# Turning the expert gates to feature-major layout on the vector engine instead of the tensor engine, with a constant block for the ungated rows

A Trainium2 kernel in raw Bass, reviewed for correctness before it was run.

## The reference

~~~python
import numpy as np
import jax
import jax.numpy as jnp
def _softmax(x, axis=-1):
    return jax.nn.softmax(x, axis=axis)
def _gelu(x):
    return jax.nn.gelu(x, approximate=True)
def _silu(x):
    return jax.nn.silu(x)
def _sigmoid(x):
    return jax.nn.sigmoid(x)
def _layernorm(x, axis=-1, eps=1e-05):
    m = jnp.mean(x, axis=axis, keepdims=True)
    v = jnp.var(x, axis=axis, keepdims=True)
    return (x - m) / jnp.sqrt(v + eps)
def _scatter_add(tgt, idx, src, axis=0):
    return tgt.at[idx].add(src)
def _segment_sum(src, seg, n):
    return jax.ops.segment_sum(src, seg, n)
kernel_name = 'mk_adaln_ffn_d1_seqx_r4_fa577a'
def setup_inputs(seed: int=0):
    np.random.seed(seed)
    _w = jnp.asarray
    def _rec_inputs():
        import jax
        import jax.numpy as jnp
        _rk = jax.random.key(seed)
        x = -8.015e-05 + 0.9999 * jax.random.normal(jax.random.fold_in(_rk, 1), (64, 64, 512), jnp.float32)
        _lenS = 64 - jax.random.randint(jax.random.fold_in(_rk, 7), (64,), 0, max(1, 64 // 4) + 1, jnp.int32)
        _lenS2 = 64 - jax.random.randint(jax.random.fold_in(_rk, 8), (64,), 0, max(1, 64 // 4) + 1, jnp.int32)
        cond_1024 = 0.00191187 + 0.999416 * jax.random.normal(jax.random.fold_in(_rk, 11), (64, 256), jnp.float32)
        return (x, cond_1024)
    x, cond_1024 = _rec_inputs()
    def _L0_cond_setup():
        import jax, jax.numpy as jnp
        import numpy as np
        B, N, V_DIM, Q_DIM = (64, 100, 512, 256)
        key = jax.random.key(seed)
        k1, k2, k3, k4 = jax.random.split(key, 4)
        v = jax.random.normal(k1, (B, N, V_DIM), dtype=jnp.float32)
        q = jax.random.normal(k2, (B, Q_DIM), dtype=jnp.float32)
        W3 = jax.random.normal(k3, (Q_DIM, V_DIM), dtype=jnp.float32) * (1.0 / np.sqrt(Q_DIM))
        b3 = jnp.zeros((V_DIM,), dtype=jnp.float32)
        W2 = jax.random.normal(k4, (V_DIM, V_DIM), dtype=jnp.float32) * (1.0 / np.sqrt(V_DIM))
        b2 = jnp.zeros((V_DIM,), dtype=jnp.float32)
        return {'v': v, 'q': q, 'W3': W3, 'b3': b3, 'W2': W2, 'b2': b2}
    _L0_cond_all = _L0_cond_setup()
    _L0_cond_in = {k: v for k, v in _L0_cond_all.items() if k in ('W3', 'b3', 'W2', 'b2')}
    del _L0_cond_all
    def _L0_ffn_setup():
        import jax, jax.numpy as jnp
        import numpy as np
        B, S, D, E, R, TOP_K = (4, 1024, 512, 6, 16, 2)
        key = jax.random.key(seed)
        ks = jax.random.split(key, 9)
        scale = 0.02
        return {'x': jax.random.normal(ks[0], (B, S, D), dtype=jnp.float32), 'W_base': jax.random.normal(ks[1], (D, D), dtype=jnp.float32) * scale, 'b_base': jax.random.normal(ks[2], (D,), dtype=jnp.float32) * scale, 'A_s': jax.random.normal(ks[3], (D, R), dtype=jnp.float32) * scale, 'B_s': jax.random.normal(ks[4], (R, D), dtype=jnp.float32) * scale, 'A_r': jax.random.normal(ks[5], (E, D, R), dtype=jnp.float32) * scale, 'B_r': jax.random.normal(ks[6], (E, R, D), dtype=jnp.float32) * scale, 'W_router': jax.random.normal(ks[7], (D, E), dtype=jnp.float32) * scale, 'b_router': jax.random.normal(ks[8], (E,), dtype=jnp.float32) * scale}
    _L0_ffn_all = _L0_ffn_setup()
    _L0_ffn_in = {k: v for k, v in _L0_ffn_all.items() if k in ('W_base', 'b_base', 'A_s', 'B_s', 'A_r', 'B_r', 'W_router', 'b_router')}
    del _L0_ffn_all
    return {'x': x, 'cond_1024': cond_1024, 'L0_cond_W3': _L0_cond_in['W3'], 'L0_cond_b3': _L0_cond_in['b3'], 'L0_cond_W2': _L0_cond_in['W2'], 'L0_cond_b2': _L0_cond_in['b2'], 'L0_ffn_W_base': _L0_ffn_in['W_base'], 'L0_ffn_b_base': _L0_ffn_in['b_base'], 'L0_ffn_A_s': _L0_ffn_in['A_s'], 'L0_ffn_B_s': _L0_ffn_in['B_s'], 'L0_ffn_A_r': _L0_ffn_in['A_r'], 'L0_ffn_B_r': _L0_ffn_in['B_r'], 'L0_ffn_W_router': _L0_ffn_in['W_router'], 'L0_ffn_b_router': _L0_ffn_in['b_router']}
def reference(x, cond_1024, L0_cond_W3, L0_cond_b3, L0_cond_W2, L0_cond_b2, L0_ffn_W_base, L0_ffn_b_base, L0_ffn_A_s, L0_ffn_B_s, L0_ffn_A_r, L0_ffn_B_r, L0_ffn_W_router, L0_ffn_b_router):
    import jax
    import jax.numpy as jnp
    def _L0_cond_ref(v, q, W3, b3, W2, b2):
        import jax, jax.numpy as jnp
        import numpy as np
        B, N, V_DIM, Q_DIM = (64, 100, 512, 256)
        q_emb = jax.nn.relu(q @ W3 + b3)
        n = v.shape[1]
        v_sum = jnp.sum(v, axis=1, keepdims=True)
        x = (n * v + v_sum) * q_emb[:, None, :]
        return jax.nn.relu(x @ W2 + b2)
    def _L0_ffn_ref(x, W_base, b_base, A_s, B_s, A_r, B_r, W_router, b_router):
        import jax, jax.numpy as jnp
        import numpy as np
        B, S, D, E, R, TOP_K = (4, 1024, 512, 6, 16, 2)
        base_out = jax.lax.stop_gradient(jnp.einsum('bsd,df->bsf', x, W_base) + b_base)
        shared_out = jnp.einsum('bsr,rf->bsf', jnp.einsum('bsd,dr->bsr', x, A_s), B_s)
        gates = jax.nn.softmax(jnp.einsum('bsd,de->bse', x, W_router) + b_router, axis=-1)
        topk_w, topk_i = jax.lax.top_k(gates, TOP_K)
        w_per_e = jnp.sum(topk_w[..., None] * jax.nn.one_hot(topk_i, E, dtype=x.dtype), axis=2)
        h = jnp.einsum('bsd,edr->bser', x, A_r)
        hw = h * w_per_e[..., None]
        routed_out = jnp.einsum('bser,erf->bsf', hw, B_r)
        return base_out + shared_out + routed_out
    x = x + _L0_ffn_ref(_L0_cond_ref(x, cond_1024, L0_cond_W3, L0_cond_b3, L0_cond_W2, L0_cond_b2), L0_ffn_W_base, L0_ffn_b_base, L0_ffn_A_s, L0_ffn_B_s, L0_ffn_A_r, L0_ffn_B_r, L0_ffn_W_router, L0_ffn_b_router)
    return x
_drawn_inputs = setup_inputs
def setup_inputs(seed=0):
    import zlib
    import numpy as np
    out = dict(_drawn_inputs(seed))
    spreads = {'L0_cond_b3': (0.0, 0.1), 'L0_cond_b2': (0.0, 2.0)}
    factors = {'L0_ffn_b_base': 42.225, 'L0_ffn_b_router': 200.0}
    for name, (base, spread) in spreads.items():
        noise = np.random.default_rng([zlib.crc32(name.encode()), seed]).standard_normal(out[name].shape)
        drawn = base * np.exp(spread * noise) if base else spread * noise
        out[name] = jnp.asarray(drawn.astype(out[name].dtype))
    for name, factor in factors.items():
        out[name] = (out[name] * factor).astype(out[name].dtype)
    return out
~~~

## The kernel before

This version passed the check below.

~~~python
import concourse.bass as bass
from concourse import mybir
from contextlib import ExitStack
def adaln_ffn(nc, x, cond, W3, b3, W2, b2, W_base, b_base, A_s, B_s, A_r, B_r, W_router, b_router, out):
    F32 = mybir.dt.float32
    F32R = mybir.dt.float32r
    ALU = mybir.AluOpType
    ACT = mybir.ActivationFunctionType
    AX = mybir.AxisListType
    P = 128
    B, N, D = x.shape
    Q = cond.shape[1]
    E, _, R = A_r.shape
    KC = D // P
    QC = Q // P
    TG = 512
    TT = TG // P
    BG = TG // N
    NG = B * N // TG
    S = 32
    NQ = P // S
    ONE = E
    SH = 16
    RO = 32
    WARM_LOAD, WARM_COPY, WARM_SPLIT = 12, 6, 3
    assert ONE < SH and SH + R <= RO and RO + E * R == P and TT == KC and NG % 2 == 0
    x_groups = x.rearrange("b n d -> (b n) d").rearrange("(g t p) d -> g p t d", t=TT, p=P)
    x_quarters = x.rearrange("b n d -> (b n) d").rearrange("(g b i) (q f) -> g q i b f", b=TG // S, i=S, q=NQ)
    out_groups = out.rearrange("b n d -> (b n) d").rearrange("(g t p) d -> g p t d", t=TT, p=P)
    ctx = ExitStack()
    with ctx:
        def sb(name, shape, dt=F32):
            return ctx.enter_context(nc.sbuf_tensor(name, shape, dt))
        def bank(name):
            return ctx.enter_context(nc.psum_tensor(name, [P, 512], F32))
        def sem(name):
            return ctx.enter_context(nc.semaphore(name))
        x_nat = [sb(f"x_nat{i}", [P, TT, D]) for i in range(2)]
        x_quart = [sb(f"x_quart{i}", [P, TG // S, KC * S]) for i in range(2)]
        xT = [sb(f"xT{i}", [P, TG]) for i in range(2)]
        out_nat = [sb(f"out_nat{i}", [P, TT, D]) for i in range(2)]
        vsum = [sb(f"vsum{i}", [P, BG]) for i in range(2)]
        x1_sum = sb("x1_sum", [P, KC, TG])
        x1_full = sb("x1_full", [P, KC, TG])
        x1_hi = [sb(f"x1_hi{i}", [P, KC, TG], F32R) for i in range(2)]
        x1_lo = [sb(f"x1_lo{i}", [P, KC, TG], F32R) for i in range(2)]
        y_full = [sb(f"y_full{i}", [P, TG]) for i in range(2)]
        y_hi = sb("y_hi", [P, KC, TG], F32R)
        y_lo = sb("y_lo", [P, KC, TG], F32R)
        h_sb = sb("h_sb", [P, TG])
        h_head = sb("h_head", [P, P])
        h_nat = sb("h_nat", [P, TT, S])
        gate_logits = h_nat[:, :, 0:E]
        hw_full = sb("hw_full", [P, TG])
        hw_hi = sb("hw_hi", [P, TG], F32R)
        hw_lo = sb("hw_lo", [P, TG], F32R)
        W2_f = sb("W2_f", [P, KC, D])
        Wb_f = sb("Wb_f", [P, KC, D])
        Wd_f = sb("Wd_f", [P, KC, P])
        Wu_f = sb("Wu_f", [P, D])
        W2_hi = sb("W2_hi", [P, KC, D], F32R)
        W2_lo = sb("W2_lo", [P, KC, D], F32R)
        Wb_hi = sb("Wb_hi", [P, KC, D], F32R)
        Wb_lo = sb("Wb_lo", [P, KC, D], F32R)
        Wd_hi = sb("Wd_hi", [P, KC, P], F32R)
        Wd_lo = sb("Wd_lo", [P, KC, P], F32R)
        Wu_hi = sb("Wu_hi", [P, D], F32R)
        Wu_lo = sb("Wu_lo", [P, D], F32R)
        idle = sb("idle", [P, 512], mybir.dt.bfloat16)
        W3_sb = sb("W3_sb", [P, QC, D])
        cond_sb = sb("cond_sb", [B, Q])
        condT = sb("condT", [P, QC, B])
        qT = sb("qT", [P, KC, B])
        b3_sb = sb("b3_sb", [P, KC])
        b2_sb = sb("b2_sb", [P, KC])
        h_bias = sb("h_bias", [P, 1])
        ident = sb("ident", [P, P])
        earlier = sb("earlier", [P, E, E])
        lmax = sb("lmax", [P, TT])
        logit = sb("logit", [P, TT, E])
        diff = sb("diff", [P, TT, E, E])
        tie = sb("tie", [P, TT, E, E])
        beats = sb("beats", [P, TT, E, E])
        rank = sb("rank", [P, TT, E])
        expo = sb("expo", [P, TT, E])
        expo_top = sb("expo_top", [P, TT, E])
        den = sb("den", [P, TT])
        rden = sb("rden", [P, TT])
        w_nat = sb("w_nat", [P, TT, P])
        m2_ps = [bank(f"m2_ps{t}") for t in range(TT)]
        m1_ps = [bank("m1_ps0"), bank("m1_ps1"), m2_ps[0], m2_ps[1]]
        hT = bank("hT")
        gate_ps = bank("gate_ps")
        q_ps = [hT, gate_ps, m2_ps[2], m2_ps[3]]
        x_loaded = [sem(f"x_loaded{i}") for i in range(2)]
        quart_loaded = [sem(f"quart_loaded{i}") for i in range(2)]
        stored = [sem(f"stored{i}") for i in range(2)]
        cond_loaded, W3_loaded, b3_loaded, b2_loaded = sem("cond_loaded"), sem("W3_loaded"), sem("b3_loaded"), sem("b2_loaded")
        W2_loaded = [sem(f"W2_loaded{c}") for c in range(KC)]
        Wb_loaded, Wd_loaded, Wu_loaded = sem("Wb_loaded"), sem("Wd_loaded"), sem("Wu_loaded")
        bias_loaded = sem("bias_loaded")
        idle_ready = sem("idle_ready")
        zeroed, ident_ready, const_ready = sem("zeroed"), sem("ident_ready"), sem("const_ready")
        bias_ready = sem("bias_ready")
        condT_done, condT_copied, q_done, qT_ready = sem("condT_done"), sem("condT_copied"), sem("q_done"), sem("qT_ready")
        W_hi_ready = sem("W_hi_ready")
        W2_lo_ready, Wb_lo_ready, Wd_lo_ready, Wu_lo_ready = sem("W2_lo_ready"), sem("Wb_lo_ready"), sem("Wd_lo_ready"), sem("Wu_lo_ready")
        xT_ready, vsum_ready, x1_sum_ready, x1_full_ready = sem("xT_ready"), sem("vsum_ready"), sem("x1_sum_ready"), sem("x1_full_ready")
        x1_hi_ready, x1_lo_ready = sem("x1_hi_ready"), sem("x1_lo_ready")
        m1_done, y_full_ready, y_hi_ready, y_lo_ready = sem("m1_done"), sem("y_full_ready"), sem("y_hi_ready"), sem("y_lo_ready")
        h_done, h_ready = sem("h_done"), sem("h_ready")
        h_head_ready, logit_ready, expo_ready, gate_step = sem("h_head_ready"), sem("logit_ready"), sem("expo_ready"), sem("gate_step")
        w_ready, wT_done = sem("w_ready"), sem("wT_done")
        hw_ready, hw_hi_ready, hw_lo_ready = sem("hw_ready"), sem("hw_hi_ready"), sem("hw_lo_ready")
        m2_done, out_ready = sem("m2_done"), sem("out_ready")
        GATE_STEPS = 9
        block = ctx.enter_context(nc.Block())
        def per_batch(ap):
            return ap.rearrange("p (b n) -> p b n", n=N)
        def nth(g, par, unit):
            return (g - par) * (unit // 2) + unit
        def steps(eng, step):
            step(0, 0, first=True, last=False)
            with eng.Fori(0, (NG - 2) // 2) as pair:
                for half in range(2):
                    step(pair * 2 + (1 + half), (1 + half) % 2, first=False, last=False)
            step(NG - 1, (NG - 1) % 2, first=False, last=True)
        @block.sync
        def _(sp):
            def at(groups, g):
                if isinstance(g, int):
                    return groups[g]
                view = groups[bass.ds(g, 1)]
                return view.rearrange("a p t d -> (a p) t d") if len(view.shape) == 4 else \
                    view.rearrange("a q p t d -> (a q) p t d")
            def load_quarters(g, par):
                quarters = at(x_quarters, g)
                for q in range(NQ):
                    sp.dma_start(x_quart[par][q * S:(q + 1) * S, :, :], quarters[q]).then_inc(quart_loaded[par], 16)
            load_quarters(0, 0)
            sp.dma_start(cond_sb[:, :], cond).then_inc(cond_loaded, 16)
            sp.dma_start(W3_sb[:, :, :], W3.rearrange("(k p) d -> p k d", p=P)).then_inc(W3_loaded, 16)
            for c in range(KC):
                sp.dma_start(W2_f[:, c, :], W2.rearrange("(p c) n -> p c n", c=KC)[:, c, :]).then_inc(W2_loaded[c], 16)
            sp.dma_start(b2_sb[:, :], b2.rearrange("(k p) -> p k", p=P), allow_slow_non_contiguous=True).then_inc(b2_loaded, 16)
            sp.wait_ge(zeroed, 4)
            sp.dma_start(Wd_f[:, :, 0:E], W_router.rearrange("(k p) e -> p k e", p=P)).then_inc(Wd_loaded, 16)
            sp.dma_start(Wd_f[:, :, SH:SH + R], A_s.rearrange("(k p) r -> p k r", p=P)).then_inc(Wd_loaded, 16)
            for k in range(KC):
                sp.dma_start(Wd_f[:, k, RO:P].rearrange("p (e r) -> p e r", r=R),
                             A_r[:, k * P:(k + 1) * P, :].rearrange("e p r -> p e r")).then_inc(Wd_loaded, 16)
            sp.dma_start(Wb_f[:, :, :], W_base.rearrange("(k p) d -> p k d", p=P)).then_inc(Wb_loaded, 16)
            load_quarters(1, 1)
            sp.dma_start(Wu_f[ONE:ONE + 1, :], b_base.rearrange("(a d) -> a d", a=1)).then_inc(Wu_loaded, 16)
            sp.dma_start(Wu_f[SH:SH + R, :], B_s).then_inc(Wu_loaded, 16)
            sp.dma_start(Wu_f[RO:P, :], B_r.rearrange("e r d -> (e r) d")).then_inc(Wu_loaded, 16)
            sp.dma_start(x_nat[0][:, :, :], x_groups[0]).then_inc(x_loaded[0], 16)
            def store(g, par):
                for t in range(TT):
                    sp.wait_ge(out_ready, TT * g + t + 1)
                    sp.dma_start(at(out_groups, g)[:, t, :], out_nat[par][:, t, :]).then_inc(stored[par], 16)
            def step(g, par, first=False):
                if not (isinstance(g, int) and g + 2 >= NG):
                    sp.wait_ge(xT_ready, KC * g + KC)
                    load_quarters(g + 2, par)
                if not first:
                    store(g - 1, 1 - par)
                if not (isinstance(g, int) and g + 1 >= NG):
                    sp.dma_start(x_nat[1 - par][:, :, :], at(x_groups, g + 1)).then_inc(x_loaded[1 - par], 16)
            step(0, 0, first=True)
            with sp.Fori(0, (NG - 4) // 2) as pair:
                for half in range(2):
                    step(pair * 2 + (1 + half), (1 + half) % 2)
            for g in range(NG - 3, NG):
                step(g, g % 2)
            store(NG - 1, (NG - 1) % 2)
            for par in range(2):
                sp.wait_ge(stored[par], 16 * TT * (NG // 2))
        @block.gpsimd
        def _(pool):
            nc.gpsimd.memset(ident[:, :], 0.0).then_inc(zeroed, 1)
            nc.gpsimd.memset(earlier[:, :, :], 1.0).then_inc(zeroed, 1)
            nc.gpsimd.memset(Wd_f[:, :, :], 0.0).then_inc(zeroed, 1)
            nc.gpsimd.memset(Wu_f[:, :], 0.0).then_inc(zeroed, 1)
            pool.wait_ge(zeroed, 2)
            nc.gpsimd.affine_select(out=ident[:, :], in_=ident[:, :], compare_op=ALU.not_equal, fill=1.0,
                                    base=0, pattern=[[-1, P]], channel_multiplier=1).then_inc(ident_ready, 1)
            nc.gpsimd.affine_select(out=earlier[:, :, :], in_=earlier[:, :, :], compare_op=ALU.is_gt, fill=0.0,
                                    base=0, pattern=[[1, E], [-1, E]], channel_multiplier=0).then_inc(const_ready, 1)
            nc.gpsimd.memset(w_nat[:, :, 0:RO], 0.0).then_inc(zeroed, 1)
            pool.wait_ge(zeroed, 5)
            nc.gpsimd.memset(w_nat[:, :, ONE:ONE + 1], 1.0).then_inc(const_ready, 1)
            nc.gpsimd.memset(w_nat[:, :, SH:SH + R], 1.0).then_inc(const_ready, 1)
            def scale(g, c):
                n = KC * g + c
                pool.wait_ge(x1_sum_ready, n + 1)
                if not (isinstance(g, int) and g == 0):
                    pool.wait_ge(x1_lo_ready, n + 1 - KC)
                nc.gpsimd.tensor_tensor(per_batch(x1_full[:, c, :]), per_batch(x1_sum[:, c, :]),
                                        qT[:, c, bass.ds(BG * g, BG)].unsqueeze(2).to_broadcast([P, BG, N]),
                                        ALU.mult).then_inc(x1_full_ready, 1)
            def W_rest(lo, full, hi, n, ready):
                pool.wait_ge(W_hi_ready, n)
                nc.gpsimd.tensor_tensor(lo, full, hi.bitcast(F32), ALU.subtract).then_inc(ready, 1)
            for c in range(KC):
                if c:
                    pool.wait_ge(qT_ready, c + 1)
                    scale(0, c)
                W_rest(W2_lo[:, c, :], W2_f[:, c, :], W2_hi[:, c, :], c + 1, W2_lo_ready)
            W_rest(Wd_lo[:, :, :], Wd_f[:, :, :], Wd_hi[:, :, :], KC + 1, Wd_lo_ready)
            for k in range(KC):
                W_rest(Wb_lo[:, k, :], Wb_f[:, k, :], Wb_hi[:, k, :], KC + 2 + k, Wb_lo_ready)
            scale(1, 0)
            scale(1, 1)
            W_rest(Wu_lo[:, :], Wu_f[:, :], Wu_hi[:, :], 2 * KC + 2, Wu_lo_ready)
            for c in range(2, KC):
                scale(1, c)
            with pool.Fori(2, NG) as g:
                for c in range(KC):
                    scale(g, c)
        @block.scalar
        def _(act):
            act.dma_start(b3_sb[:, :], b3.rearrange("(p c) -> p c", c=KC)).then_inc(b3_loaded, 16)
            act.wait_ge(ident_ready, 1)
            nc.scalar.activation(h_bias[:, :], ident[:, ONE:ONE + 1], ACT.Copy).then_inc(bias_ready, 1)
            act.wait_ge(bias_ready, 1)
            act.dma_start(h_bias[0:E, :], b_router.rearrange("(e a) -> e a", a=1)).then_inc(bias_loaded, 16)
            def x1_split(g, par, c):
                act.wait_ge(x1_full_ready, KC * g + c + 1)
                nc.scalar.activation(x1_hi[par][:, c, :], x1_full[:, c, :], ACT.Copy).then_inc(x1_hi_ready, 1)
            def relu(g, m, first):
                n = KC * g + m
                act.wait_ge(m1_done, n + 1)
                if not (first and m < 2):
                    act.wait_ge(y_lo_ready, n - 1)
                nc.scalar.activation(y_full[m % 2][:, :], m1_ps[m][:, :], ACT.Relu,
                                     bias=b2_sb[:, m:m + 1]).then_inc(y_full_ready, 1)
                nc.scalar.activation(y_hi[:, m, :], m1_ps[m][:, :], ACT.Relu,
                                     bias=b2_sb[:, m:m + 1]).then_inc(y_hi_ready, 1)
            act.wait_ge(condT_done, 1)
            nc.scalar.activation(condT[:, :, :], hT[:, 0:QC * B].rearrange("p (k b) -> p k b", b=B), ACT.Copy).then_inc(condT_copied, 1)
            act.wait_ge(b3_loaded, 16)
            for c in range(KC):
                act.wait_ge(q_done, c + 1)
                nc.scalar.activation(qT[:, c, :], q_ps[c][:, 0:B], ACT.Relu,
                                     bias=b3_sb[:, c:c + 1]).then_inc(qT_ready, 1)
                if c:
                    x1_split(0, 0, c - 1)
                act.wait_ge(W2_loaded[c], 16)
                nc.scalar.activation(W2_hi[:, c, :], W2_f[:, c, :], ACT.Copy).then_inc(W_hi_ready, 1)
            act.wait_ge(Wd_loaded, 16 * (2 + KC))
            nc.scalar.activation(Wd_hi[:, :, :], Wd_f[:, :, :], ACT.Copy).then_inc(W_hi_ready, 1)
            act.wait_ge(Wb_loaded, 16)
            for k in range(KC):
                if k == KC // 2:
                    x1_split(0, 0, KC - 1)
                nc.scalar.activation(Wb_hi[:, k, :], Wb_f[:, k, :], ACT.Copy).then_inc(W_hi_ready, 1)
            act.wait_ge(b2_loaded, 16)
            act.wait_ge(bias_loaded, 16)
            def step(g, par, first, last):
                def split(c):
                    if not last:
                        x1_split(g + 1, 1 - par, c)
                for m in range(KC):
                    relu(g, m, first)
                    if not first and m:
                        split(m - 1)
                if first:
                    act.wait_ge(Wu_loaded, 48)
                    nc.scalar.activation(Wu_hi[:, :], Wu_f[:, :], ACT.Copy).then_inc(W_hi_ready, 1)
                act.wait_ge(h_done, g + 1)
                if not first:
                    act.wait_ge(logit_ready, g)
                for q in range(NQ):
                    nc.scalar.activation(h_head[q * S:(q + 1) * S, :], hT[0:S, q * P:(q + 1) * P], ACT.Identity,
                                         bias=h_bias[0:S, 0:1]).then_inc(h_head_ready, 1)
                if not first:
                    act.wait_ge(hw_ready, g)
                nc.scalar.activation(h_sb[:, :], hT[:, :], ACT.Identity, bias=h_bias[:, 0:1]).then_inc(h_ready, 1)
                if first:
                    split(0)
                    split(1)
                act.wait_ge(logit_ready, g + 1)
                nc.scalar.activation(expo[:, :, :], logit[:, :, :], ACT.Exp).then_inc(expo_ready, 1)
                if first:
                    split(2)
                split(3)
                act.wait_ge(hw_ready, g + 1)
                nc.scalar.activation(hw_hi[:, :], hw_full[:, :], ACT.Copy).then_inc(hw_hi_ready, 1)
            steps(act, step)
        @block.vector
        def _(dve):
            nc.vector.memset(idle[:, :], 0.0).then_inc(idle_ready, 1)
            def turn_x(g, par, c):
                if c == 0:
                    dve.wait_ge(quart_loaded[par], nth(g, par, 16 * NQ))
                nc.vector.transpose(xT[c % 2][:, :], x_quart[par][:, :, :].rearrange("p b (i c) -> p c b i", c=KC)[:, c]).then_inc(xT_ready, 1)
            def sum_x(g, c):
                dve.wait_ge(xT_ready, KC * g + c + 1)
                nc.vector.tensor_reduce(vsum[c % 2][:, :], per_batch(xT[c % 2][:, :]), AX.X,
                                        ALU.add).then_inc(vsum_ready, 1)
            def add_sum(g, c):
                n = KC * g + c
                dve.wait_ge(vsum_ready, n + 1)
                if not (isinstance(g, int) and g == 0):
                    dve.wait_ge(x1_full_ready, n + 1 - KC)
                nc.vector.scalar_tensor_tensor(
                    out=per_batch(x1_sum[:, c, :]), in0=per_batch(xT[c % 2][:, :]), scalar=float(N),
                    in1=vsum[c % 2][:, :].unsqueeze(2).to_broadcast([P, BG, N]),
                    op0=ALU.mult, op1=ALU.add).then_inc(x1_sum_ready, 1)
            def x1_sums(g, par, c):
                turn_x(g, par, c)
                sum_x(g, c)
                add_sum(g, c)
            def x1_rest(g, par, c):
                dve.wait_ge(x1_hi_ready, KC * g + c + 1)
                nc.vector.tensor_tensor(x1_lo[par][:, c, :], x1_full[:, c, :],
                                        x1_hi[par][:, c, :].bitcast(F32), ALU.subtract).then_inc(x1_lo_ready, 1)
            def y_rest(g, m):
                dve.wait_ge(y_hi_ready, KC * g + m + 1)
                nc.vector.tensor_tensor(y_lo[:, m, :], y_full[m % 2][:, :],
                                        y_hi[:, m, :].bitcast(F32), ALU.subtract).then_inc(y_lo_ready, 1)
            x1_sums(0, 0, 0)
            turn_x(0, 0, 1)
            sum_x(0, 1)
            dve.wait_ge(x1_sum_ready, 1)
            dve.wait_ge(qT_ready, 1)
            nc.vector.tensor_tensor(per_batch(x1_full[:, 0, :]), per_batch(x1_sum[:, 0, :]),
                                    qT[:, 0, 0:BG].unsqueeze(2).to_broadcast([P, BG, N]),
                                    ALU.mult).then_inc(x1_full_ready, 1)
            add_sum(0, 1)
            x1_rest(0, 0, 0)
            for c in range(2, KC):
                x1_sums(0, 0, c)
                x1_rest(0, 0, c - 1)
            x1_rest(0, 0, KC - 1)
            dve.wait_ge(const_ready, 3)
            def rank_experts(g):
                done = GATE_STEPS * g
                dve.wait_ge(h_head_ready, NQ * (g + 1))
                nc.vector.transpose(h_nat[:, :, :], h_head[:, :].rearrange("p (b i) -> p b i", i=S)).then_inc(gate_step, 1)
                dve.wait_ge(gate_step, done + 1)
                nc.vector.tensor_reduce(lmax[:, :], gate_logits, AX.X, ALU.max).then_inc(gate_step, 1)
                dve.wait_ge(gate_step, done + 2)
                nc.vector.tensor_tensor(logit[:, :, :], gate_logits,
                                        lmax[:, :].unsqueeze(2).to_broadcast([P, TT, E]),
                                        ALU.subtract).then_inc(logit_ready, 1)
                dve.wait_ge(logit_ready, g + 1)
                nc.vector.tensor_tensor(diff[:, :, :, :],
                                        logit[:, :, :].unsqueeze(2).to_broadcast([P, TT, E, E]),
                                        logit[:, :, :].unsqueeze(3).to_broadcast([P, TT, E, E]),
                                        ALU.subtract).then_inc(gate_step, 1)
                dve.wait_ge(gate_step, done + 3)
                flat = "p t e j -> p t (e j)"
                nc.vector.scalar_tensor_tensor(
                    out=tie[:, :, :, :].rearrange(flat), in0=diff[:, :, :, :].rearrange(flat), scalar=0.0,
                    in1=earlier[:, :, :].rearrange("p e j -> p (e j)").unsqueeze(1).to_broadcast([P, TT, E * E]),
                    op0=ALU.is_ge, op1=ALU.mult).then_inc(gate_step, 1)
                dve.wait_ge(gate_step, done + 4)
                nc.vector.scalar_tensor_tensor(
                    out=beats[:, :, :, :].rearrange(flat), in0=diff[:, :, :, :].rearrange(flat), scalar=0.0,
                    in1=tie[:, :, :, :].rearrange(flat), op0=ALU.is_gt, op1=ALU.max).then_inc(gate_step, 1)
                dve.wait_ge(gate_step, done + 5)
                nc.vector.tensor_reduce(rank[:, :, :], beats[:, :, :, :], AX.X, ALU.add).then_inc(gate_step, 1)
            def gates(g, first):
                done = GATE_STEPS * g
                dve.wait_ge(expo_ready, g + 1)
                nc.vector.tensor_reduce(den[:, :], expo[:, :, :], AX.X, ALU.add).then_inc(gate_step, 1)
                dve.wait_ge(gate_step, done + 7)
                nc.vector.scalar_tensor_tensor(out=expo_top[:, :, :], in0=rank[:, :, :], scalar=1.5,
                                               in1=expo[:, :, :], op0=ALU.is_lt, op1=ALU.mult).then_inc(gate_step, 1)
                nc.vector.reciprocal(rden[:, :], den[:, :]).then_inc(gate_step, 1)
                dve.wait_ge(gate_step, done + 9)
                if not first:
                    dve.wait_ge(wT_done, g)
                nc.vector.tensor_tensor(w_nat[:, :, RO:P].rearrange("p t (e r) -> p t e r", r=R),
                                        expo_top[:, :, :].unsqueeze(3).to_broadcast([P, TT, E, R]),
                                        rden[:, :].unsqueeze(2).unsqueeze(3).to_broadcast([P, TT, E, R]),
                                        ALU.mult).then_inc(w_ready, 1)
            def add_x(g, par, tiles):
                for t in tiles:
                    if t == 0:
                        if not (isinstance(g, int) and g < 2):
                            dve.wait_ge(stored[par], (g - par) * (8 * TT))
                        dve.wait_ge(x_loaded[par], nth(g, par, 16))
                    dve.wait_ge(m2_done, TT * g + t + 1)
                    nc.vector.tensor_tensor(out_nat[par][:, t, :], m2_ps[t][:, :], x_nat[par][:, t, :],
                                            ALU.add).then_inc(out_ready, 1)
            def step(g, par, first, last):
                def sums(c):
                    if not last:
                        x1_sums(g + 1, 1 - par, c)
                def rest(c):
                    if not last:
                        x1_rest(g + 1, 1 - par, c)
                if first:
                    sums(0)
                    y_rest(g, 0)
                    turn_x(1, 1, 1)
                    y_rest(g, 1)
                    sum_x(1, 1)
                    y_rest(g, 2)
                    add_sum(1, 1)
                    y_rest(g, 3)
                    sums(2)
                else:
                    add_x(g - 1, 1 - par, [0])
                    y_rest(g, 0)
                    add_x(g - 1, 1 - par, [1, 2, 3])
                    sums(0)
                    sums(1)
                    y_rest(g, 1)
                    rest(0)
                    y_rest(g, 2)
                    sums(2)
                    y_rest(g, 3)
                    rest(1)
                    sums(3)
                rank_experts(g)
                gates(g, first)
                if first:
                    rest(0)
                    sums(3)
                    rest(1)
                rest(2)
                if not first:
                    rest(3)
                dve.wait_ge(wT_done, g + 1)
                if not first:
                    dve.wait_ge(hw_hi_ready, g)
                dve.wait_ge(h_ready, g + 1)
                nc.vector.tensor_tensor(hw_full[:, :], h_sb[:, :], gate_ps[:, :], ALU.mult).then_inc(hw_ready, 1)
                if first:
                    rest(3)
                dve.wait_ge(hw_hi_ready, g + 1)
                nc.vector.tensor_tensor(hw_lo[:, :], hw_full[:, :], hw_hi[:, :].bitcast(F32),
                                        ALU.subtract).then_inc(hw_lo_ready, 1)
            step(0, 0, first=True, last=False)
            step(1, 1, first=False, last=False)
            step(2, 0, first=False, last=False)
            with dve.Fori(0, (NG - 4) // 2) as pair:
                for half in range(2):
                    step(pair * 2 + (3 + half), (1 + half) % 2, first=False, last=False)
            step(NG - 1, 1, first=False, last=True)
            add_x(NG - 1, (NG - 1) % 2, range(TT))
        @block.tensor
        def _(pe):
            def keep_warm(n):
                for _ in range(n):
                    nc.tensor.matmul(m2_ps[0][:, :], idle[:, 0:P], idle[:, :], start=True, stop=True)
            pe.wait_ge(idle_ready, 1)
            keep_warm(WARM_LOAD)
            pe.wait_ge(ident_ready, 1)
            pe.wait_ge(cond_loaded, 16)
            for k in range(QC):
                last = nc.tensor.transpose(hT[:, k * B:(k + 1) * B], cond_sb[:, k * P:(k + 1) * P], ident[0:B, 0:B])
            last.then_inc(condT_done, 1)
            keep_warm(WARM_COPY)
            def product(psum, terms, start, stop):
                for i, (lhsT, rhs) in enumerate(terms):
                    mm = nc.tensor.matmul(psum, lhsT, rhs, start=start and i == 0,
                                          stop=stop and i == len(terms) - 1)
                return mm
            def m1(g, par, m):
                cols = slice(m * P, (m + 1) * P)
                if m >= 2:
                    pe.wait_ge(out_ready, TT * (g - 1) + m - 1)
                for k in range(KC):
                    if m == 0:
                        pe.wait_ge(x1_lo_ready, KC * g + k + 1)
                    mm = product(m1_ps[m][:, :], [(W2_hi[:, k, cols], x1_hi[par][:, k, :]),
                                                 (W2_hi[:, k, cols], x1_lo[par][:, k, :]),
                                                 (W2_lo[:, k, cols], x1_hi[par][:, k, :])], k == 0, k == KC - 1)
                mm.then_inc(m1_done, 1)
            def m1_first():
                def chunk(m, k, W, x1):
                    return nc.tensor.matmul(m1_ps[m][:, :], W[:, k, m * P:(m + 1) * P], x1[0][:, k, :],
                                            start=k == 0 and W is W2_hi and x1 is x1_hi,
                                            stop=k == KC - 1 and x1 is x1_lo)
                for k in range(KC - 1):
                    pe.wait_ge(x1_hi_ready, k + 1)
                    pe.wait_ge(W_hi_ready, k + 1)
                    for m in range(KC):
                        chunk(m, k, W2_hi, x1_hi)
                    pe.wait_ge(W2_lo_ready, k + 1)
                    for m in range(KC):
                        chunk(m, k, W2_lo, x1_hi)
                    pe.wait_ge(x1_lo_ready, k + 1)
                    for m in range(KC):
                        chunk(m, k, W2_hi, x1_lo)
                pe.wait_ge(W2_lo_ready, KC)
                pe.wait_ge(x1_hi_ready, KC)
                for m in range(KC):
                    chunk(m, KC - 1, W2_hi, x1_hi)
                    chunk(m, KC - 1, W2_lo, x1_hi)
                    if m == 0:
                        pe.wait_ge(x1_lo_ready, KC)
                    chunk(m, KC - 1, W2_hi, x1_lo).then_inc(m1_done, 1)
            def h(g, k, first):
                if k == 0 and first:
                    pe.wait_ge(Wd_lo_ready, 1)
                elif k == 0:
                    pe.wait_ge(h_ready, g)
                pe.wait_ge(y_hi_ready, KC * g + k + 1)
                product(hT[:, :], [(Wd_hi[:, k, :], y_hi[:, k, :]),
                                   (Wd_lo[:, k, :], y_hi[:, k, :])], k == 0, False)
                pe.wait_ge(y_lo_ready, KC * g + k + 1)
                mm = product(hT[:, :], [(Wd_hi[:, k, :], y_lo[:, k, :])], False, k == KC - 1)
                if k == KC - 1:
                    mm.then_inc(h_done, 1)
            def m2(t, k, first):
                toks = slice(t * P, (t + 1) * P)
                if first and t == 2:
                    pe.wait_ge(Wb_lo_ready, k + 1)
                product(m2_ps[t][:, :], [(y_hi[:, k, toks], Wb_hi[:, k, :]),
                                        (y_hi[:, k, toks], Wb_lo[:, k, :]),
                                        (y_lo[:, k, toks], Wb_hi[:, k, :])], k == 0, False)
            def up(t):
                toks = slice(t * P, (t + 1) * P)
                product(m2_ps[t][:, :], [(hw_hi[:, toks], Wu_hi[:, :]),
                                        (hw_hi[:, toks], Wu_lo[:, :]),
                                        (hw_lo[:, toks], Wu_hi[:, :])], False, True).then_inc(m2_done, 1)
            def turn_gates(g):
                pe.wait_ge(w_ready, g + 1)
                gate_cols = gate_ps[:, :].rearrange("r (q b i) -> r b q i", q=NQ, i=S)
                for b in range(TT):
                    mm = nc.tensor.transpose(gate_cols[:, b], w_nat[:, b, :], ident[:, :])
                mm.then_inc(wT_done, 1)
            def finish(g):
                pe.wait_ge(hw_lo_ready, g + 1)
                for t in range(TT):
                    up(t)
            pe.wait_ge(W3_loaded, 16)
            pe.wait_ge(condT_copied, 1)
            for c in range(KC):
                for k in range(QC):
                    mm = nc.tensor.matmul(q_ps[c][:, 0:B], W3_sb[:, k, :].rearrange("p (f c) -> p c f", c=KC)[:, c],
                                          condT[:, k, :], start=(k == 0), stop=(k == QC - 1))
                mm.then_inc(q_done, 1)
            keep_warm(WARM_SPLIT)
            def step(g, par, first, last):
                if first:
                    m1_first()
                else:
                    m1(g, par, 0)
                    finish(g - 1)
                    for m in range(1, KC):
                        m1(g, par, m)
                lead, *others = (2, 3, 0, 1) if first else (0, 1, 2, 3)
                if first:
                    for k in range(KC):
                        h(g, k, first)
                        if k < KC - 1:
                            m2(lead, k, first)
                    m2(lead, KC - 1, first)
                else:
                    for k in range(KC - 1):
                        h(g, k, first)
                    m2(lead, 0, first)
                    m2(lead, 1, first)
                    h(g, KC - 1, first)
                    m2(lead, 2, first)
                    m2(lead, 3, first)
                    pe.wait_ge(out_ready, TT * g)
                rest = [(t, k) for t in others for k in range(KC)]
                cut = len(rest) - (2 * KC - 1 if last else KC // 2)
                for t, k in rest[:cut]:
                    m2(t, k, first)
                turn_gates(g)
                if not last:
                    for t, k in rest[cut:]:
                        m2(t, k, first)
                    if first:
                        pe.wait_ge(Wu_lo_ready, 1)
                else:
                    for t, k in rest[cut:-3]:
                        m2(t, k, first)
                    pe.wait_ge(hw_lo_ready, g + 1)
                    for t in range(TT - 1):
                        up(t)
                    for t, k in rest[-3:]:
                        m2(t, k, first)
                    up(TT - 1)
            steps(pe, step)
_INS = ['x', 'cond_1024', 'L0_cond_W3', 'L0_cond_b3', 'L0_cond_W2', 'L0_cond_b2', 'L0_ffn_W_base', 'L0_ffn_b_base',
        'L0_ffn_A_s', 'L0_ffn_B_s', 'L0_ffn_A_r', 'L0_ffn_B_r', 'L0_ffn_W_router', 'L0_ffn_b_router']
_OUTS = [((64, 64, 512), 'float32')]
def kernel(**inputs):
    import numpy as _np
    import concourse.bacc as _bacc
    from concourse import mybir as _mybir
    from concourse.bass_utils import run_bass_kernel_spmd as _run
    nc = _bacc.Bacc("TRN2", target_bir_lowering=False, num_devices=1)
    arrays, args = {}, []
    for name in _INS:
        a = _np.ascontiguousarray(inputs[name])
        arrays[f"in_{name}_dram"] = a
        args.append(nc.dram_tensor(f"in_{name}_dram", a.shape, _mybir.dt.from_np(a.dtype), kind="ExternalInput").ap())
    for i, (shape, dtype) in enumerate(_OUTS):
        dt = _mybir.dt.from_np(_np.dtype(dtype))
        args.append(nc.dram_tensor(f"out_{i}_dram", shape, dt, kind="ExternalOutput").ap())
    adaln_ffn(nc, *args)
    r = _run(nc, [arrays], core_ids=[0])
    return r.results[0]["out_0_dram"]
~~~

## The change

The gate weights are computed token-major in `w_nat` and must be multiplied into the feature-major hidden rows `h_sb`. This version drops the four tensor-engine transposes into a PSUM bank and turns the gates with twelve 32x32-block vector transposes into an SBUF tile, `gatesT`. The first 32 rows of `gatesT` (router logits, the one-row for the base bias, the shared adapter) are set to 1.0 once, so `w_nat` shrinks to the 96 routed columns. The tensor engine no longer stops in the middle of its base products to wait for the gates.

~~~diff
--- before.py
+++ after.py
@@ -85,14 +85,15 @@
         expo = sb("expo", [P, TT, E])
         expo_top = sb("expo_top", [P, TT, E])
         den = sb("den", [P, TT])
         rden = sb("rden", [P, TT])
-        w_nat = sb("w_nat", [P, TT, P])
+        w_nat = sb("w_nat", [P, TT, E * R])
+        gatesT = sb("gatesT", [P, TG])
         m2_ps = [bank(f"m2_ps{t}") for t in range(TT)]
         m1_ps = [bank("m1_ps0"), bank("m1_ps1"), m2_ps[0], m2_ps[1]]
         hT = bank("hT")
-        gate_ps = bank("gate_ps")
-        q_ps = [hT, gate_ps, m2_ps[2], m2_ps[3]]
+        spare = bank("spare")
+        q_ps = [hT, spare, m2_ps[2], m2_ps[3]]
         x_loaded = [sem(f"x_loaded{i}") for i in range(2)]
         quart_loaded = [sem(f"quart_loaded{i}") for i in range(2)]
         stored = [sem(f"stored{i}") for i in range(2)]
         cond_loaded, W3_loaded, b3_loaded, b2_loaded = sem("cond_loaded"), sem("W3_loaded"), sem("b3_loaded"), sem("b2_loaded")
@@ -186,12 +187,9 @@
             nc.gpsimd.affine_select(out=ident[:, :], in_=ident[:, :], compare_op=ALU.not_equal, fill=1.0,
                                     base=0, pattern=[[-1, P]], channel_multiplier=1).then_inc(ident_ready, 1)
             nc.gpsimd.affine_select(out=earlier[:, :, :], in_=earlier[:, :, :], compare_op=ALU.is_gt, fill=0.0,
                                     base=0, pattern=[[1, E], [-1, E]], channel_multiplier=0).then_inc(const_ready, 1)
-            nc.gpsimd.memset(w_nat[:, :, 0:RO], 0.0).then_inc(zeroed, 1)
-            pool.wait_ge(zeroed, 5)
-            nc.gpsimd.memset(w_nat[:, :, ONE:ONE + 1], 1.0).then_inc(const_ready, 1)
-            nc.gpsimd.memset(w_nat[:, :, SH:SH + R], 1.0).then_inc(const_ready, 1)
+            nc.gpsimd.memset(gatesT[0:RO, :], 1.0).then_inc(const_ready, 1)
             def scale(g, c):
                 n = KC * g + c
                 pool.wait_ge(x1_sum_ready, n + 1)
                 if not (isinstance(g, int) and g == 0):
@@ -333,9 +331,9 @@
             for c in range(2, KC):
                 x1_sums(0, 0, c)
                 x1_rest(0, 0, c - 1)
             x1_rest(0, 0, KC - 1)
-            dve.wait_ge(const_ready, 3)
+            dve.wait_ge(const_ready, 2)
             def rank_experts(g):
                 done = GATE_STEPS * g
                 dve.wait_ge(h_head_ready, NQ * (g + 1))
                 nc.vector.transpose(h_nat[:, :, :], h_head[:, :].rearrange("p (b i) -> p b i", i=S)).then_inc(gate_step, 1)
@@ -370,11 +368,9 @@
                 nc.vector.scalar_tensor_tensor(out=expo_top[:, :, :], in0=rank[:, :, :], scalar=1.5,
                                                in1=expo[:, :, :], op0=ALU.is_lt, op1=ALU.mult).then_inc(gate_step, 1)
                 nc.vector.reciprocal(rden[:, :], den[:, :]).then_inc(gate_step, 1)
                 dve.wait_ge(gate_step, done + 9)
-                if not first:
-                    dve.wait_ge(wT_done, g)
-                nc.vector.tensor_tensor(w_nat[:, :, RO:P].rearrange("p t (e r) -> p t e r", r=R),
+                nc.vector.tensor_tensor(w_nat[:, :, :].rearrange("p t (e r) -> p t e r", r=R),
                                         expo_top[:, :, :].unsqueeze(3).to_broadcast([P, TT, E, R]),
                                         rden[:, :].unsqueeze(2).unsqueeze(3).to_broadcast([P, TT, E, R]),
                                         ALU.mult).then_inc(w_ready, 1)
             def add_x(g, par, tiles):
@@ -421,16 +417,21 @@
                 if first:
                     rest(0)
                     sums(3)
                     rest(1)
+                dve.wait_ge(w_ready, g + 1)
                 rest(2)
                 if not first:
                     rest(3)
-                dve.wait_ge(wT_done, g + 1)
+                for q in range(NQ):
+                    for f in range(1, NQ):
+                        nc.vector.transpose(gatesT[f * S:(f + 1) * S, q * P:(q + 1) * P],
+                                            w_nat[q * S:(q + 1) * S, :, (f - 1) * S:f * S]).then_inc(wT_done, 1)
+                dve.wait_ge(wT_done, NQ * (NQ - 1) * (g + 1))
                 if not first:
                     dve.wait_ge(hw_hi_ready, g)
                 dve.wait_ge(h_ready, g + 1)
-                nc.vector.tensor_tensor(hw_full[:, :], h_sb[:, :], gate_ps[:, :], ALU.mult).then_inc(hw_ready, 1)
+                nc.vector.tensor_tensor(hw_full[:, :], h_sb[:, :], gatesT[:, :], ALU.mult).then_inc(hw_ready, 1)
                 if first:
                     rest(3)
                 dve.wait_ge(hw_hi_ready, g + 1)
                 nc.vector.tensor_tensor(hw_lo[:, :], hw_full[:, :], hw_hi[:, :].bitcast(F32),
@@ -519,14 +520,8 @@
                 toks = slice(t * P, (t + 1) * P)
                 product(m2_ps[t][:, :], [(hw_hi[:, toks], Wu_hi[:, :]),
                                         (hw_hi[:, toks], Wu_lo[:, :]),
                                         (hw_lo[:, toks], Wu_hi[:, :])], False, True).then_inc(m2_done, 1)
-            def turn_gates(g):
-                pe.wait_ge(w_ready, g + 1)
-                gate_cols = gate_ps[:, :].rearrange("r (q b i) -> r b q i", q=NQ, i=S)
-                for b in range(TT):
-                    mm = nc.tensor.transpose(gate_cols[:, b], w_nat[:, b, :], ident[:, :])
-                mm.then_inc(wT_done, 1)
             def finish(g):
                 pe.wait_ge(hw_lo_ready, g + 1)
                 for t in range(TT):
                     up(t)
@@ -565,9 +560,8 @@
                 rest = [(t, k) for t in others for k in range(KC)]
                 cut = len(rest) - (2 * KC - 1 if last else KC // 2)
                 for t, k in rest[:cut]:
                     m2(t, k, first)
-                turn_gates(g)
                 if not last:
                     for t, k in rest[cut:]:
                         m2(t, k, first)
                     if first:
~~~

## The check

The check is the build for the chip, then a run in the instruction-level simulator with its race detector on. The run must end, and the outputs must be finite and agree with the reference within bounds. The ways it can end:

A. it passes
B. a data race: two accesses to the same memory (SBUF, PSUM or DRAM) that nothing orders, a PSUM bank conflict among them
C. a semaphore race: a wait that different increments can meet, or an increment or clear that is not ordered with a wait and can change what the wait sees
D. deadlock or hang: instructions wait on each other for ever, whether the build finds the cycle, the simulator stops, or the run times out
E. NaN or inf turns up in an output or on the way
F. wrong values: finite, but they differ from the reference by more than the check allows
G. a read of memory that was never written or still holds another tile's data, or an access out of bounds
H. the build refuses the kernel: no space, an operand or instruction that the hardware rules do not allow, or a check of the builder such as low-precision accumulation
I. the chip stops the program with an error

## The review, before the run

**Layout of the new transposes (riskiest for values).** `h_head` puts row r of tokens q*128+j on partition q*32+r. After the `h_nat` transpose, partition q*32+i, block b holds token q*128+b*32+i, so `w_nat[q*32+i, b, er]` belongs to that token.

The new call reads `w_nat[q * S:(q + 1) * S, :, (f - 1) * S:f * S]`, four 32x32 blocks, and writes `gatesT[f * S:(f + 1) * S, q * P:(q + 1) * P]`. Element (i, b, c) lands at row f*32+c, column q*128+b*32+i. That is row RO+er with er=(f-1)*32+c, at the right token. f runs 1..3 and covers all 96 columns; q runs 0..3 and covers 512 tokens.

**Ungated rows.** All of rows 0..31 are now 1.0, where only row 6 and rows 16..31 were before. Rows 0..5 of `hw_full` become finite logits and rows 7..15 stay 0. `Wu_f` is zero in rows 0..5 and 7..15, so `Wu_hi` and `Wu_lo` are too, and nothing is added. Row 6 is 0+1 from `h_bias`, times 1.

**`w_nat`.** The write increments `w_ready`, and `dve.wait_ge(w_ready, g + 1)` precedes the transposes. The next write follows the previous trip's `wT_done` wait, so dropping `wait_ge(wT_done, g)` is safe. The multiply covers all 4x96 columns.

**`gatesT`.** Twelve disjoint writes are followed by `dve.wait_ge(wT_done, NQ * (NQ - 1) * (g + 1))`, then the `hw_full` read. Increments are 12 per trip, 96 over 8 groups, matching 12(g+1) each trip. The next trip's transposes follow the wait on `hw_hi_ready` g+1, which ACT raises only after `hw_ready`; the old read is finished. The Pool memset touches partitions 0..31 only and is covered by `const_ready` 2: one increment from `earlier`, one from the memset.

**`zeroed`.** It now reaches 4. The remaining waits ask for 2 and 4; the wait for 5 is gone with its memset.

**Orders lost with `turn_gates`.** `hw_full(g)` formerly waited for a PE transpose that followed `finish(g - 1)`. That protected `hw_hi` and `hw_lo` from being overwritten while `up` read them. It still holds: `hw_full(g)` waits `h_ready` g+1, ACT raises that after `h_done` g+1, and PE issues that last `h` product after `finish(g - 1)` in the same step. ACT's `hw_hi` and DVE's `hw_lo` come after that.

Writes of `y_hi` and `y_lo` for g+1 still wait through `m1_done` of g+1, behind all `m2` of g. `x1_hi` and `x1_lo` are reused only after `m1_done` of the following group. `hT` is guarded by `h_ready`, and `m2_ps` by `out_ready`. None of these used the removed `w_ready` wait on PE.

**PSUM.** Still eight banks. `spare` holds only `q_ps[1]` in the prologue.

**Deadlock.** PE loses a wait, and DVE's new waits are on its own earlier increments. The order of `rest`, `sums` and gates against ACT and Pool is unchanged.

**Space.** SBUF per partition was about 206.2 kB; minus 512 B for `w_nat`, plus 2048 B for `gatesT`, gives about 207.8 kB. The Trainium skill's SBUF page gives 224 KiB less 16 KiB of descriptor scratch, about 208 KiB, so it fits.

**Operands.** The transposes are fp32, 32 partitions, starting at 0/32/64/96, with a 3-D input and 2-D output like the existing `xT` transpose. The skill's VectorE page describes exactly this transpose of independent 32x32 blocks. Each has one tensor input, and the two inputs of `hw_full` both start at partition 0, so the mixed-quadrant hang does not arise.

**Numerics.** Transposes move bits, so the gate values are unchanged.

**Least trusted place.** Nine of the twelve transposes read one quadrant and write another. The earlier DVE transposes keep the same start partition on both sides, so a builder rule or a simulator reading against moving quadrants would show first here. Nothing shown forbids it.

Chances: A 0.89, B 0.03, C 0.01, D 0.01, E 0.005, F 0.02, G 0.005, H 0.025, I 0.005.
Forecast: A.

## The result

The version passed the check.

## Which parts matter

Each of these was run through the same check:

- the change without its part at lines 93 to 193 (from `gate_ps = bank("gate_ps")`) of the kernel before: read memory that it had not written, or went out of bounds ("RuntimeError: Attempt to read data for sbuf tensor gatesT (id: 65) accessed memory that's partially uninitialized")
- the change without its part at lines 337 to 376 (from `dve.wait_ge(const_ready, 3)`) of the kernel before: was refused by the build ("IndexError: slice (Some(32), Some(128), None) for dimension 2 is out of range [0, 96] for [128, 4, 96] /   line 289, in adaln_ffn: @block.vector /   line 441, in _: step(0, 0, first=True, last=False)")

## Why

**Constant rows of `gatesT`.** `hw_full` reads all 128 rows through `gatesT[:, :]`, but the transposes write only rows 32 to 127, since f runs from 1 to 3. Rows 0 to 31 come from one Pool instruction, `nc.gpsimd.memset(gatesT[0:RO, :], 1.0).then_inc(const_ready, 1)`.

The run without the part that holds this memset decides the point. It stopped with "Attempt to read data for sbuf tensor gatesT (id: 65) accessed memory that's partially uninitialized".

Ordering comes from `dve.wait_ge(const_ready, 2)`. There are exactly two increments, one from the `earlier` select and one from this memset, so the wait cannot pass before both. The old count of 3 could never be met, and DVE would wait for ever (not run by itself).

**Ones where zeros used to be.** Rows 0 to 5 and 7 to 15 were formerly multiplied by 0 and are now multiplied by 1. The result is unchanged because `Wu_f` is zeroed first and the loads fill only row `ONE`, rows `SH:SH + R` and rows `RO:P`. Nonzero weights in the router rows would have added logits to the output (not run).

**Width of `w_nat`.** The tile has `E * R` = 96 columns, so the multiply had to move from `RO:P` to the whole tile. With the old slice the build refused: "is out of range [0, 96] for [128, 4, 96]". That run also kept the wait for 3, but it stopped at the slice and shows nothing about the wait.

**Index mapping.** `w_nat[q*32+i, b, er]` holds token q*128+b*32+i. Turning its blocks puts column (f-1)*32+c on row f*32+c, and block b, lane i on column q*128+b*32+i. That is row `RO` + er at the same token, matching `h_sb`. Writing `f` for `q` in the partition slice of `w_nat` would give finite wrong gates (not run).

**Write, read and reuse on DVE.** `dve.wait_ge(w_ready, g + 1)` orders the multiply before the transposes. `dve.wait_ge(wT_done, NQ * (NQ - 1) * (g + 1))` orders all twelve before `hw_full`. The count is 12 per group and 96 over eight groups.

The next write of `w_nat` follows that second wait, so the removed `dve.wait_ge(wT_done, g)` is not missed. The next transposes follow `dve.wait_ge(hw_hi_ready, g + 1)`, which ACT raises only after `hw_ready`, so the old `gatesT` has been read. Leaving out either new wait would leave a same-engine read-after-write unguarded (not run).

**Orders that ran through `turn_gates`.** `hw_full` of group g used to wait for a PE instruction behind `finish(g - 1)`. That was one guard of `hw_hi` and `hw_lo` while `up` read them.

The order survives in at least two other ways, both already in the kernel before. PE issues `finish(g - 1)` before the `h` product that raises `h_done`, ACT raises `h_ready` after `h_done`, and DVE waits `dve.wait_ge(h_ready, g + 1)`. Also, `add_x` of group g - 1 waits on `m2_done` for all four `up` calls of that group before DVE reaches `hw_full` of group g.

**What is not settled.** The pass covers the whole kernel. The two partial runs show only that the memset part and the slice part are needed. No run isolates the new DVE waits or the removal of the PE wait, and no timing is shown.

## On a chip

The pass leaves open whether a chip turns 32x32 blocks from one partition quadrant into another as the simulator does: the Trainium skill's VectorE page describes a 32x32 block transpose into SBUF but does not speak of a changed start quadrant. That page's hang rule needs an instruction with two SBUF tensor inputs in different quadrants; the transposes have one input each, and both inputs of `hw_full` start at partition 0. `hw_full` now has two SBUF inputs, which by the skill's SBUF page contend with GpSimd reads, a cost in time that no run above measures.

## The review in hindsight

The forecast was right. A useful step was to look beyond the new tile and ask what the deleted PE work had ordered. The review found that "`hw_full(g)` formerly waited for a PE transpose that followed `finish(g - 1)`" and traced the replacement through `h_done` and `h_ready`. It did not name the second order, through `m2_done` in `add_x`.

It also counted `const_ready` to two and `wT_done` to twelve per group from the code. It worked the transpose out index by index instead of trusting that shapes matched.

Both partial runs touch places it had treated. It named the Pool memset as the source of rows 0 to 31, and noted that the multiply covers all 4x96 columns. It put its least trust in the move between quadrants and said that nothing shown forbids it; the build and the simulator accepted that move.

No real flaw appears.

## What to carry to other kernels

When a full-width operand is assembled from several writers, list which rows each one fills: in the run without the part that holds the memset of the ungated rows, the simulator refused the read. When a tile is narrowed, follow every slice of it, since one old slice made the build refuse the kernel. By the Trainium skill's VectorE page, consecutive Vector instructions do not make a read-after-write safe, so a read-after-write in work moved onto that engine needs a wait that covers the write, or an explicit drain.
